# A change to a kernel

A Trainium2 kernel in raw Bass. Each change is traced through the code before it is run; then its result is given, and at the end why.

## The inputs

From the reference program:

~~~python
kernel_name = 'mk_metaformer_d1_conv_nchw128_r2_7d71d3'
_drawn_inputs = setup_inputs
def setup_inputs(seed: int=0):
    np.random.seed(seed)
    _w = jnp.asarray
    def _rec_inputs():
        import jax
        import jax.numpy as jnp
        _gk = jax.random.key(seed)
        x = 7.22e-05 + 1 * jax.random.normal(jax.random.fold_in(_gk, 1), (16, 64, 32, 32), jnp.float32)
        return x
    x = _rec_inputs()
    def _L0_conv_setup():
        import jax, jax.numpy as jnp
        import numpy as np
        from jax import lax
        def _conv2d_nchw(x, w, pad_h):
            return lax.conv_general_dilated(x, w, window_strides=(1, 1), padding=((pad_h, pad_h), (0, 0)), dimension_numbers=('NCHW', 'OIHW', 'NCHW'))
        key = jax.random.key(seed)
        ks = jax.random.split(key, 7)
        B, C, S, W = (16, 64, 32, 32)
        NH = 64
        return {'image': jax.random.normal(ks[0], (B, C, S, W), dtype=jnp.float32), 'w_itos': jax.random.normal(ks[1], (4 * NH, C, 3, 1), dtype=jnp.float32) * 0.05, 'b_itos': jax.random.normal(ks[2], (4 * NH,), dtype=jnp.float32) * 0.05, 'w_stos': jax.random.normal(ks[3], (4 * NH, NH, 3, 1), dtype=jnp.float32) * 0.05, 'b_stos': jax.random.normal(ks[4], (4 * NH,), dtype=jnp.float32) * 0.05, 'h0': jax.random.normal(ks[5], (NH, W, 1), dtype=jnp.float32), 'c0': jax.random.normal(ks[6], (NH, W, 1), dtype=jnp.float32)}
    _L0_conv_all = _L0_conv_setup()
    _L0_conv_in = {k: v for k, v in _L0_conv_all.items() if k in ('w_itos', 'b_itos', 'w_stos', 'b_stos', 'h0', 'c0')}
    del _L0_conv_all
    def _L0_ffn_setup():
        import jax, jax.numpy as jnp
        import numpy as np
        B, S, D, E, H, O, K = (256, 1024, 64, 32, 256, 64, 8)
        key = jax.random.key(seed)
        k0, k1, k2, k3 = jax.random.split(key, 4)
        x = jax.random.normal(k0, (B, S, D), dtype=jnp.float32)
        gate_w = jax.random.normal(k1, (E, D), dtype=jnp.float32) * (1.0 / np.sqrt(D))
        gate_b = jnp.zeros((E,), dtype=jnp.float32)
        weight1 = jax.random.uniform(k2, (E, D + 1, H), dtype=jnp.float32, minval=-1.0, maxval=1.0) * (1.0 / np.sqrt(D + 1))
        weight2 = jax.random.uniform(k3, (E, H + 1, O), dtype=jnp.float32, minval=-1.0, maxval=1.0) * (1.0 / np.sqrt(H + 1))
        return {'x': x, 'gate_w': gate_w, 'gate_b': gate_b, 'weight1': weight1, 'weight2': weight2}
    _L0_ffn_all = _L0_ffn_setup()
    _L0_ffn_in = {k: v for k, v in _L0_ffn_all.items() if k in ('gate_w', 'gate_b', 'weight1', 'weight2')}
    del _L0_ffn_all
    return {'x': x, 'L0_conv_w_itos': _L0_conv_in['w_itos'], 'L0_conv_b_itos': _L0_conv_in['b_itos'], 'L0_conv_w_stos': _L0_conv_in['w_stos'], 'L0_conv_b_stos': _L0_conv_in['b_stos'], 'L0_conv_h0': _L0_conv_in['h0'], 'L0_conv_c0': _L0_conv_in['c0'], 'L0_ffn_gate_w': _L0_ffn_in['gate_w'], 'L0_ffn_gate_b': _L0_ffn_in['gate_b'], 'L0_ffn_weight1': _L0_ffn_in['weight1'], 'L0_ffn_weight2': _L0_ffn_in['weight2']}
def setup_inputs(seed=0):
    import zlib
    import numpy as np
    out = dict(_drawn_inputs(seed))
    spreads = {'L0_ffn_gate_b': (0.0, 0.1)}
    factors = {'L0_conv_b_stos': 3.137,
     'L0_ffn_gate_w': 8.0,
     'L0_ffn_weight1': 8.0,
     'L0_ffn_weight2': 8.0}
    for name, (base, spread) in spreads.items():
        noise = np.random.default_rng([zlib.crc32(name.encode()), seed]).standard_normal(out[name].shape)
        drawn = base * np.exp(spread * noise) if base else spread * noise
        out[name] = jnp.asarray(drawn.astype(out[name].dtype))
    for name, factor in factors.items():
        out[name] = (out[name] * factor).astype(out[name].dtype)
    return out
~~~

## The kernel

This version passes the check below. Parts that the changes do not touch are left out, as marked.

~~~python
from contextlib import ExitStack
import concourse.bass as bass
from concourse import mybir
F32 = mybir.dt.float32
F16 = mybir.dt.float16
ACT = mybir.ActivationFunctionType
ALU = mybir.AluOpType
AX = mybir.AxisListType
B, C, S, W = 16, 64, 32, 32
E, K, H = 32, 8, 256
NB = B // 2
HALF_E = E // 2
COLS = NB * W
RT = 4
TOK = RT * W
NT = S // RT
NG = NB // 2
QUAD = 4
GATES = 4 * C
LAST = S - 1
GATE_ORDER = (3, 2, 0, 1)
O, F, I, G = range(4)
# ... lines 23 to 31 left out
YS = 4
DMA = 16
BN = 6
MARK = 3.0e38
X_LOADS = ((0, 1), (1, 2), (2, 4), (4, 8))
# ... lines 37 to 42 stand in the diff
def metaformer(nc, x, w_itos, b_itos, w_stos, b_stos, h0, c0, gate_w, gate_b, w1, w2, out, scratch0, scratch1):
    ctx = ExitStack()
    with ctx:
        def sb(name, shape, dt=F32):
            return ctx.enter_context(nc.sbuf_tensor(name, shape, dt))
        def sem(name):
            return ctx.enter_context(nc.semaphore(name))
# ... lines 50 to 52 left out
        w_mean = sb("w_mean", [128, 2, 2])
        h_first = sb("h_first", [128, W])
        c_first = sb("c_first", [128, W])
        w_stack = sb("w_stack", [128, 2, N_TAPS, 128])
        w_hi = sb("w_hi", [128, N_TAPS, GATES], F16)
# ... lines 58 to 66 stand in the diff
        b1_rows = sb("b1_rows", [128, H])
        row_expert = sb("row_expert", [128, E // 4, E])
        w2s = sb("w2s", [128, E, 2, C])
        b2_rows = sb("b2_rows", [E, C])
        b2 = sb("b2", [C, E])
        xc = sb("xc", [128, NB, NT, TOK])
# ... lines 73 to 75 left out
        r0t = sb("r0t", [B, 2, TOK])
        rb_xr = sb("rb_xr", [128, 2, NB * TOK])
        rb = rb_xr[:, 0, :].rearrange("p (b t) -> p b t", b=NB)
        xr = rb_xr[:, 1, :].rearrange("p (s b w) -> p s b w", s=RT, b=NB)
        x_split = sb("x_split", [128, 2, 2, RT * COLS], F16)
        x_hi, x_lo = ([x_split[:, p, m, :].rearrange("p (s c) -> p s c", s=RT) for p in range(2)] for m in range(2))
        h_hi = [sb(f"h_hi{p}", [128, NB, PAD], F16) for p in range(2)]
        h_lo = [sb(f"h_lo{p}", [128, NB, PAD], F16) for p in range(2)]
# ... lines 84 to 87 left out
        xtok = sb("xtok", [128, NT, B, C])
# ... lines 89 to 91 left out
        r1t = sb("r1t", [B, TOK])
        rbf = sb("rbf", [128, NG, TOK])
        lgr = sb("lgr", [128, 2, NG, TOK])
        lg = sb("lg", [128, NG, NT, TOK])
        cands = sb("cands", [128, NG, 2 * K])
        top = sb("top", [128, NG, K])
        top_e = sb("top_e", [128, NG, K])
        gb_max = sb("gb_max", [128, NG])
        gb_sub = sb("gb_sub", [128, NG])
        esum = sb("esum", [128, NG])
        rsum = sb("rsum", [128, NG])
        pooled = sb("pooled", [128, NG, C])
        pmean = sb("pmean", [128, NG])
        tail_room = sb("tail_room", [128, NG * NT * TOK])
        exps = [tail_room[:, NT * TOK * g:NT * TOK * g + NT * TOK] for g in range(NG)]
        marked = x_split[:, :, :, :].rearrange("p a m k -> p (a m k)").bitcast(F32).rearrange("p (g k) -> p g k", g=2)
        ys = [tail_room[:, NT * TOK * b:NT * TOK * b + NT * TOK] for b in range(4)] + \
            [xtok[:, 2 + b, :, :].rearrange("p b c -> p (b c)") for b in range(4)]
        hid = xtok[:, 0:2, :, :].rearrange("p a b c -> p (a b c)").rearrange("p (q h) -> p q h", h=H)
        hid_t = rb_xr[:, :, :].rearrange("p a (q k j) -> p (a q) k j", k=2, j=128)
        pick_t = rb_xr[:, :, :].rearrange("p a (t e) -> p a t e", e=128)
        pool_t = w_stack[:, :, :, :].rearrange("p a n k -> p (a n k)")[:, 0:HALF_E * E].rearrange("p (e i) -> p e i", i=E)
# ... lines 114 to 128 stand in the diff
        O_BANKS, OT_BANKS, OB_BANK = psum[0:2], psum[4:6], psum[0]
        Y_BANKS = psum[6:8] + psum[2:4] + [psum[1]] + psum[4:6] + [psum[0]]
        def ps_weights(n):
            return psum[W_BANKS[n]][:, GATES * (n % 2 if n < 2 else (n - 3) % 2 if n > 2 else 0):][:, 0:GATES]
        s_const = sem("s_const")
        s_pool_room = sem("s_pool_room")
        s_conv_w_in = sem("s_conv_w_in")
        s_gate_w_in = sem("s_gate_w_in")
        s_bias_kept = sem("s_bias_kept")
        s_gate_centered = sem("s_gate_centered")
        s_gate_turned = sem("s_gate_turned")
        s_gate_kept = sem("s_gate_kept")
        s_raw_logits = sem("s_raw_logits")
# ... lines 142 to 145 left out
        s_w_turned = sem("s_w_turned")
        s_w_hi = sem("s_w_hi")
        s_w_lo = sem("s_w_lo")
        s_bias_in = sem("s_bias_in")
        s_bias_sum = sem("s_bias_sum")
# ... lines 151 to 157 stand in the diff
        s_x0_in = [sem(f"s_x0_in{k}") for k in range(2)]
        s_x_turned = sem("s_x_turned")
        s_x_stats = sem("s_x_stats")
        s_x_var = sem("s_x_var")
        s_r0 = sem("s_r0")
        s_r0_turned = sem("s_r0_turned")
# ... lines 164 to 191 left out
        s_r1_kept = sem("s_r1_kept")
        s_r1_stored = sem("s_r1_stored")
        s_rbf_in = sem("s_rbf_in")
        s_logits = sem("s_logits")
        s_scaled_logits = sem("s_scaled_logits")
# ... lines 197 to 209 left out
        s_pick = [sem(f"s_pick{g}") for g in range(NG)]
# ... lines 211 to 223 left out
        s_o_n = sem("s_o_n")
        s_y = sem("s_y")
        s_y_sum = sem("s_y_sum")
# ... lines 227 to 231 left out
        block = ctx.enter_context(nc.Block())
        @block.sync
        def _(q):
            def load_x(u, halves):
                for h in halves:
                    q.dma_start(xc[half(h), :, u, :], x_cm[h, :, :, u * TOK:u * TOK + TOK]).then_inc(s_x[u], DMA)
            def load_later(n):
# ... lines 239 to 242 left out
                some = slice(E // 4 * m, E // 4 * m + E // 4)
                if n % 2 == 0:
                    q.dma_start(w1s[half(m % 2), E // 4 * (m // 2):E // 4 * (m // 2) + E // 4, :],
# ... lines 246 to 249 left out
            def spread_r0(u):
# ... lines 251 to 253 left out
                wait(q, s_xr, 2 * (u - 1))
                for h in range(2):
                    q.dma_start(rb[half(h), :, :], scratch0[u % 2].rearrange("(b h) t -> h b t", h=2)[h]
                                .partition_broadcast(C)).then_inc(s_rb_in, DMA)
            def spread_r1(u):
                q.wait_ge(s_r1_kept, u + 1)
                wait(q, s_rbf_in, QUAD * DMA * u)
# ... lines 261 to 269 stand in the diff
                q.dma_start(w_rows[:, 0, n, :], w[0:128].rearrange("o c k one -> o (c k one)")).then_inc(s_conv_w_in, DMA)
            load_x(1, (0, 1))
            for h in range(2):
                q.dma_start(h_first[half(h), :], h0.rearrange("c w one -> c (w one)")).then_inc(s_init_in, DMA)
                q.dma_start(c_first[half(h), :], c0.rearrange("c w one -> c (w one)")).then_inc(s_init_in, DMA)
            for h in range(2):
# ... lines 276 to 284 stand in the diff
            for k in range(4):
                q.dma_start(b1_rows[E * k:E * k + E // 4, :], w1[E // 4 * k:E // 4 * k + E // 4, C, :]).then_inc(s_b1_in, DMA)
            load_x(3, (0, 1))
            spread_r0(1)
            for t in range(NT):
# ... lines 290 to 294 left out
                    load_later(t if t < 2 else 2 * t - 1)
            for b in range(NB):
                q.wait_ge(s_y_sum, 2 * b + 2)
                q.dma_start(out_cm[0, :, b, :], ys[b][half(0), :]).then_inc(s_out[0], DMA)
            for h in range(2):
# ... lines 300 to 306 stand in the diff
                            base=0, pattern=[[-1, 128]], channel_multiplier=1).then_inc(s_const, 1)
            p.memset(pow_exp[:, :], -0.5).then_inc(s_const, 1)
            for par in range(2):
                p.memset(h_hi[par][:, :, :], 0.0).then_inc(s_const, 1)
                p.memset(h_lo[par][:, :, :], 0.0).then_inc(s_const, 1)
            p.memset(x_hi[1][:, RT - 1, :], 0.0).then_inc(s_const, 1)
            p.memset(x_lo[1][:, RT - 1, :], 0.0).then_inc(s_const, 1)
            def residual(t, i):
                n = RT * t + i
                p.wait_ge(s_h_lo, n + 2)
                here = xc[:, :, t, W * i:W * i + W]
                p.tensor_tensor(here, here, h32[:, i % 2, :].rearrange("p (b w) -> p b w", w=W), ALU.add) \
                    .then_inc(s_x1, 1)
            def scale_rows(u, k):
                p.wait_ge(s_rb_in, 2 * DMA * u)
                p.wait_ge(s_x_lo, 2 * u + k - 1)
                toks = slice(2 * W * k, 2 * W * k + 2 * W)
                p.tensor_tensor(xr[:, 2 * k:2 * k + 2, :, :], xc[:, :, u, toks].rearrange("p b (s w) -> p s b w", w=W),
                                rb[:, :, toks].rearrange("p b (s w) -> p s b w", w=W), ALU.mult).then_inc(s_xr, 1)
            def lo_of_x(u, k):
                p.wait_ge(s_x_hi, 2 * u + k + 1)
                rows = slice(2 * k, 2 * k + 2)
                p.tensor_tensor(x_lo[u % 2][:, rows, :], xr[:, rows, :, :].rearrange("p s b w -> p s (b w)"),
                                x_hi[u % 2][:, rows, :], ALU.subtract).then_inc(s_x_lo, 1)
# ... lines 331 to 337 left out
            def rsqrt1(u):
                p.wait_ge(s_x1_var, 4 * u + 4)
                wait(p, s_r1_turned, u - 1)
                p.tensor_tensor(r1[:, u % 2, :], v1[:, 3, :], pow_exp[:, :], ALU.pow).then_inc(s_r1, 1)
            def scale_tokens(u, k):
                p.wait_ge(s_r1, u + 1)
                p.wait_ge(s_xtok, 2 * u + 2)
                here = xtok[:, u, 8 * k:8 * k + 8, :]
                p.tensor_tensor(here, here, r1[:, u % 2, 8 * k:8 * k + 8].unsqueeze(2).to_broadcast([128, 8, C]),
                                ALU.mult).then_inc(s_xtok_scaled, 1)
            p.wait_ge(s_const, 3)
            for k in range(2):
                p.wait_ge(s_x_var, 4 * k + 4)
                part = slice(8 * k, 8 * k + 8)
                p.tensor_tensor(r0[:, 0, part], v0[:, 3, part], pow_exp[:, part], ALU.pow).then_inc(s_r0, 1)
            p.wait_ge(s_bias_in, 4 * DMA)
            p.tensor_tensor(b_rows[:, 0, :], b_rows[:, 0, :], b_rows[:, 1, :], ALU.add).then_inc(s_bias_sum, 1)
            p.wait_ge(s_bias_sum, 1)
            p.wait_ge(s_init_in, 4 * DMA)
            p.tensor_copy(cell[:, 0, :].rearrange("p (b w) -> p b w", w=W),
                          c_first[:, :].unsqueeze(1).to_broadcast([128, NB, W])).then_inc(s_first_cell, 1)
            p.wait_ge(s_h_hi, 1)
            p.tensor_tensor(h_lo[0][:, :, 1:W + 1], h_first[:, :].unsqueeze(1).to_broadcast([128, NB, W]),
                            h_hi[0][:, :, 1:W + 1], ALU.subtract).then_inc(s_h_lo, 1)
# ... lines 362 to 394 left out
            for k in range(2):
                p.wait_ge(s_x1_var, 4 * NT + 4 * k)
                part = slice(8 * k, 8 * k + 8)
# ... lines 398 to 402 left out
            tokens = lg[:, 1, :, :].rearrange("p t k -> p (t k)")
            p.tensor_tensor(tokens, tokens, exps[1], ALU.subtract).then_inc(s_pick[1], 1)
        @block.scalar
        def _(a):
            def hi_of_x0():
                for k in range(2):
                    a.wait_ge(s_x0_turned, k + 1)
                    a.activation(x_hi[0][:, :, 4 * W * k:4 * W * k + 4 * W].rearrange("p s (b w) -> p s b w", w=W),
                                 ps_t[k][:, :].rearrange("p (b s w) -> p s b w", s=RT, w=W), ACT.Copy) \
                        .then_inc(s_x_hi, 1)
            def hi_of_x(u, k):
                a.wait_ge(s_xr, 2 * (u - 1) + k + 1)
                rows = slice(2 * k, 2 * k + 2)
                a.activation(x_hi[u % 2][:, rows, :], xr[:, rows, :, :].rearrange("p s b w -> p s (b w)"), ACT.Copy) \
                    .then_inc(s_x_hi, 1)
            def hi_part(slot, par):
                a.activation(h_hi[par][:, :, 1:W + 1], h32[:, slot, :].rearrange("p (b w) -> p b w", w=W), ACT.Copy) \
                    .then_inc(s_h_hi, 1)
            def step(n):
# ... lines 422 to 424 left out
                if n == LAST:
                    a.activation(pmean[:, :], pow_exp[:, 0:NG], ACT.Exp).then_inc(s_exp_table, 1)
                    return
                a.wait_ge(s_pre[I], n + 1)
                wait(a, s_ig, 2 * n)
# ... lines 430 to 442 left out
            def keep_tokens(u):
                for k in range(2):
                    a.wait_ge(s_x1_turned, 2 * u + k + 1)
                    a.activation(xtok[:, u, 8 * k:8 * k + 8, :].rearrange("p b c -> p (b c)"), ps_t[k][:, :], ACT.Copy) \
                        .then_inc(s_xtok, 1)
            def keep_r0t(u):
                a.wait_ge(s_r0_turned, u)
                wait(a, s_r0_stored, DMA * (u - 2))
                a.activation(r0t[:, u % 2, :], ps_r[0:B, 0:TOK], ACT.Copy).then_inc(s_r0_kept, 1)
            def keep_r1t(u):
                a.wait_ge(s_r1_turned, u + 1)
                wait(a, s_r1_stored, DMA * u)
# ... lines 455 to 462 stand in the diff
                a.dma_start(w_rows[:, 1, n, :], w[128:256].rearrange("o c k one -> o (c k one)")).then_inc(s_conv_w_in, DMA)
            a.wait_ge(s_const, 3)
            a.activation(pmean[:, :], pow_exp[:, 0:NG], ACT.Sigmoid).then_inc(s_table, 1)
            a.wait_ge(s_conv_w_in, 4 * DMA)
# ... lines 467 to 471 left out
            a.activation(w_mean[:, :, :], w_sum[:, :, :], ACT.Copy, scale=-1.0 / C).then_inc(s_w_mean, 1)
# ... lines 473 to 478 left out
            def hi_of_weights(n):
                a.wait_ge(s_w_turned, W_READY[n])
                a.activation(w_hi[:, n, :], ps_weights(n), ACT.Copy).then_inc(s_w_hi, 1)
# ... lines 482 to 485 left out
            a.activation(h_hi[0][:, :, 1:W + 1], h_first[:, :].unsqueeze(1).to_broadcast([128, NB, W]), ACT.Copy) \
# ... lines 487 to 491 left out
            a.activation(bias[:, :], pre[G][:, 0:4], ACT.Copy).then_inc(s_bias_kept, 1)
            a.wait_ge(s_bias_kept, 1)
            for t in range(NT):
# ... lines 495 to 504 left out
                    hi_of_x(t + 1, 1)
                else:
                    keep_logits(NT - 2)
                step(RT * t + 3)
# ... lines 509 to 519 stand in the diff
                a.wait_ge(s_top, 2 * g + 2)
                a.activation(gb_max[:, g:g + 1], top[:, g, 0:1], ACT.Identity, bias=gbias[:, :]).then_inc(s_sub, 1)
                a.wait_ge(s_sub, 2 * g + 1)
                a.activation(gb_sub[:, g:g + 1], gb_max[:, g:g + 1], ACT.Identity, bias=gbias[:, :], scale=-1.0) \
                    .then_inc(s_sub, 1)
                a.wait_ge(s_sub, 2 * g + 2)
                tokens = lg[:, g, :, :].rearrange("p t k -> p (t k)")
# ... lines 527 to 530 left out
            def keep_picks(g):
                if g > 1:
                    a.wait_ge(s_pooled, g - 1)
                for k in range(2):
                    a.wait_ge(s_picks_turned, 2 * g + k + 1)
                    a.activation(pick_t[:, g % 2, 4 * k:4 * k + 4, :].rearrange("p t e -> p (t e)"),
                                 PICK_BANKS[2 * (g % 2) + k][:, :], ACT.Copy).then_inc(s_picks_kept, 1)
# ... lines 538 to 542 left out
            for g in range(1, NG):
                keep_picks(g)
            a.wait_ge(s_rsum, NG)
# ... lines 546 to 548 left out
            for r in range(2):
                a.activation(pool_t[half(r), :, 0:B].rearrange("p (a n) i -> p a n i", a=2),
                             PT_BANK[0:C, :].rearrange("p (i a r n) -> p r a n i", a=2, r=2, n=E // 4)[:, r, :, :, :],
                             ACT.Copy).then_inc(s_pool_t, 1)
# ... lines 553 to 556 left out
            for m in range(2):
                a.wait_ge(s_o_img, m + 1)
                a.activation(o_img[:, 4 * C * m:4 * C * m + 4 * C], O_BANKS[m][:, 0:4 * C], ACT.Copy) \
                    .then_inc(s_o_img_kept, 1)
            for b in range(NB):
                a.wait_ge(s_y_sum, 2 * b + 2)
                a.dma_start(out_cm[1, :, b, :], ys[b][half(1), :]).then_inc(s_out[1], DMA)
        @block.vector
        def _(v):
            def variances(st, var, s_var, done, eps):
                v.tensor_tensor(var[:, 0, :], st[:, :, 1], st[:, :, 4], ALU.subtract).then_inc(s_var, 1)
                v.scalar_tensor_tensor(var[:, 1, :], st[:, :, 2], C * eps, st[:, :, 5], ALU.add, ALU.add) \
                    .then_inc(s_var, 1)
                v.wait_ge(s_var, done + 1)
                v.scalar_tensor_tensor(var[:, 2, :], var[:, 0, :], 0.25, var[:, 0, :], ALU.mult, ALU.mult) \
                    .then_inc(s_var, 1)
                v.wait_ge(s_var, done + 3)
                v.scalar_tensor_tensor(var[:, 3, :], var[:, 1, :], 1.0 / C, var[:, 2, :], ALU.mult, ALU.add) \
                    .then_inc(s_var, 1)
            def stats0(u, banks, k, a=0, z=8):
                v.wait_ge(s_x_turned, 2 * u + k + 1)
                for b in range(a, z):
                    ins = v.bn_stats(st0[:, u % 2, 8 * k + b, :], banks[k][:, C * b:C * b + C])
                if z == 8:
                    ins.then_inc(s_x_stats, 1)
            def variances0(u):
                v.wait_ge(s_x_stats, 2 * u + 2)
                wait(v, s_r0, u + 1)
                variances(st0[:, u % 2, :, :], v0, s_x_var, 4 * u + 4, EPS_CONV)
            def scale_tokens0(k):
                v.wait_ge(s_r0, k + 1)
                v.tensor_tensor(xtok[:, 0, 8 * k:8 * k + 8, :], ps_t[k][:, :].rearrange("p (b c) -> p b c", c=C),
                                r0[:, 0, 8 * k:8 * k + 8].unsqueeze(2).to_broadcast([128, 8, C]), ALU.mult) \
                    .then_inc(s_x0_scaled, 1)
            def lo_of_x0(k):
                v.wait_ge(s_x_hi, k + 1)
                cols = slice(4 * W * k, 4 * W * k + 4 * W)
                v.tensor_tensor(x_lo[0][:, :, cols].rearrange("p s (b w) -> p s b w", w=W),
                                ps_t[k][:, :].rearrange("p (b s w) -> p s b w", s=RT, w=W),
                                x_hi[0][:, :, cols].rearrange("p s (b w) -> p s b w", w=W), ALU.subtract) \
                    .then_inc(s_x_lo, 1)
            def lo_part(n, slot, par):
                v.wait_ge(s_h_hi, n + 2)
                v.tensor_tensor(h_lo[par][:, :, 1:W + 1], h32[:, slot, :].rearrange("p (b w) -> p b w", w=W),
                                h_hi[par][:, :, 1:W + 1], ALU.subtract).then_inc(s_h_lo, 1)
            def new_state(n):
# ... lines 603 to 605 left out
                wait(v, s_cell, n)
                wait(v, s_x1, n - 1)
                v.tensor_tensor(h32[:, par, :], cell[:, par, :], pre[O][:, 0:COLS], ALU.mult).then_inc(s_h32, 1)
            def new_cell(n):
                par = n % 2
                v.wait_ge(s_sg_f, n + 1)
                v.tensor_tensor(pre[F][:, 0:COLS], pre[F][:, 0:COLS], cell[:, par, :], ALU.mult).then_inc(s_fc, 1)
                v.wait_ge(s_sg_i, n + 1)
                v.wait_ge(s_th_g, n + 1)
                for h in range(2):
                    v.tensor_tensor(ig[half(h), :], sg_i[half(1 - h), :], pre[G][half(1 - h), 0:COLS], ALU.mult) \
# ... lines 617 to 619 left out
                v.tensor_tensor(cell[:, 1 - par, :], pre[F][:, 0:COLS], ig[:, :], ALU.add).then_inc(s_cell, 1)
            def best_early(g):
                v.wait_ge(s_scaled_logits, EARLY)
                v.max(cands[:, g, 0:K], lg[:, g, 0:EARLY, :].rearrange("p t k -> p (t k)")).then_inc(s_early, 1)
            def stats1(u, a, b):
                v.wait_ge(s_xtok, 2 * u + 2)
                for k in range(a, b):
                    ins = v.bn_stats(st1[:, k, :], xtok[:, u, k, :])
                if b == B:
                    ins.then_inc(s_x1_stats, 1)
            def variances1(u, count):
                v.wait_ge(s_x1_stats, count)
                wait(v, s_r1, u)
                variances(st1, v1, s_x1_var, 4 * u, EPS_FFN)
# ... lines 634 to 641 stand in the diff
            for k in range(2):
                stats0(0, ps_t, k)
                v.wait_ge(s_x_stats, k + 1)
                part = slice(8 * k, 8 * k + 8)
                variances(st0[:, 0, part, :], v0[:, :, part], s_x_var, 4 * k, EPS_CONV)
# ... lines 647 to 652 left out
            lo_of_x0(0)
            lo_of_weights(H_TAPS[2])
            lo_of_x0(1)
            for k in range(2):
                stats0(1, psum[6:8], k)
# ... lines 658 to 675 stand in the diff
                    variances0(2)
                if i == 0 and 0 < t and u - 1 < NT:
                    variances0(u - 1)
                if i == 1 and t > 0:
                    stats1(t - 1, 8, 12)
# ... lines 681 to 715 left out
            v.tensor_tensor(pre[O][:, 0:COLS], cell[:, LAST % 2, :], pre[O][:, 0:COLS], ALU.mult).then_inc(s_last_h, 1)
            v.wait_ge(s_last_h, 1)
            here = xc[:, :, NT - 1, W * (RT - 1):W * RT]
            v.tensor_tensor(here, here, pre[O][:, 0:COLS].rearrange("p (b w) -> p b w", w=W), ALU.add) \
                .then_inc(s_last_x1, 1)
            best_early(NG - 1)
            wait(v, s_r1, NT - 1)
            for k in range(2):
                v.wait_ge(s_x1_turned, 2 * NT - 1 + k)
                for b in range(8):
                    ins = v.bn_stats(st1[:, 8 * k + b, :], ps_t[k][:, C * b:C * b + C])
                ins.then_inc(s_x1_stats, 1)
                v.wait_ge(s_x1_stats, NT + k)
                part = slice(8 * k, 8 * k + 8)
                variances(st1[:, part, :], v1[:, :, part], s_x1_var, 4 * (NT - 1 + k), EPS_FFN)
            def tokens(g):
                return lg[:, g, :, :].rearrange("p t k -> p (t k)")
            def best(g):
                v.wait_ge(s_r1_spread, g + 1)
                v.tensor_tensor(lg[:, g, NT - 2:NT, :], lgr[:, :, g, :],
                                RB_BANKS[g][:, 0:2 * TOK].rearrange("p (m t) -> p m t", t=TOK), ALU.mult) \
                    .then_inc(s_last_logits, 1)
                v.wait_ge(s_last_logits, g + 1)
                v.max(cands[:, g, K:2 * K], lg[:, g, EARLY:NT, :].rearrange("p t k -> p (t k)")).then_inc(s_top, 1)
# ... lines 740 to 744 left out
            def pick(g):
                v.wait_ge(s_exp, g + 1)
                v.wait_ge(s_marked, {0: 1, 2: 3, 3: 4}[g])
                v.scalar_tensor_tensor(tokens(g), marked[:, g % 2, :], MARK, exps[g], ALU.is_ge, ALU.mult) \
# ... lines 749 to 754 left out
            v.wait_ge(s_raw_logits, 2)
            v.wait_ge(s_scaled_logits, NT - 2)
            v.wait_ge(s_early, NG)
# ... lines 758 to 768 left out
            v.wait_ge(s_rsum, NG)
            for g in range(NG):
                v.wait_ge(s_pooled, g + 1)
                v.tensor_scalar(pooled[:, g, :], POOL_BANKS[g][:, 0:C], rsum[:, g:g + 1], None, ALU.mult) \
                    .then_inc(s_centered, 1)
                v.wait_ge(s_centered, 3 * g + 1)
                v.tensor_reduce(pmean[:, g:g + 1], pooled[:, g, :], AX.X, ALU.add).then_inc(s_centered, 1)
                v.wait_ge(s_centered, 3 * g + 2)
                v.scalar_tensor_tensor(pooled[:, g, :], pmean[:, g:g + 1].to_broadcast([128, C]), -1.0 / C,
                                       pooled[:, g, :], ALU.mult, ALU.add).then_inc(s_centered, 1)
# ... lines 779 to 782 left out
            for m in range(2):
                v.wait_ge(s_o_turned, m + 1)
                experts = slice(HALF_E * m, HALF_E * m + HALF_E)
                v.tensor_tensor(o_t[:, :, experts].rearrange("p i (q j) -> p i q j", j=QUAD),
                                OT_BANKS[m][0:C, :].rearrange("p (q j i) -> p i q j", q=4, j=QUAD)[:, 0:B, :, :],
# ... lines 788 to 802 stand in the diff
            def turn(out_, in_, rows):
                return pe.transpose(out_, in_, ident[0:rows, 0:rows])
            def products(gates, passes, first, s_done=None):
                for m, (w, tap, data) in enumerate(passes):
                    for gate in gates:
                        for h in range(2):
                            to = half(1 - h) if gate in SWAPPED else half(h)
                            ins = pe.matmul(pre[gate][to, 0:COLS], w[half(h), tap, C * GATE_ORDER[gate]:][:, 0:C],
                                            data[half(h)], start=first and m == 0,
                                            stop=s_done is not None and m == len(passes) - 1)
                        if s_done is not None and m == len(passes) - 1:
                            ins.then_inc(s_done[gate], 1)
# ... lines 815 to 837 left out
            def turn_in(banks, image):
                for k in range(2):
                    for b in range(4):
                        ins = turn(banks[k][:, 128 * b:128 * b + 128], image(4 * k + b), 128)
                    ins.then_inc(s_x_turned, 1)
            def turn_r0(u):
                pe.wait_ge(s_r0, u + 2)
                turn(ps_r[0:B, 0:TOK], r0[:, u % 2, :], 128).then_inc(s_r0_turned, 1)
            def turn_x1(u):
# ... lines 847 to 849 left out
                wait(pe, s_xtok, 2 * u)
                for k in range(2):
                    pe.wait_ge(s_x_stats, min(2 * (u + AHEAD) + k + 1, 2 * NT))
                    for b in range(4):
                        ins = turn(ps_t[k][:, 128 * b:128 * b + 128], xc[:, 4 * k + b, u, :], 128)
                    ins.then_inc(s_x1_turned, 1)
            def logits(u):
                if u < NT - 1:
# ... lines 858 to 865 stand in the diff
                turn(ps_r[0:B, 0:TOK], r1[:, u % 2, :], 128).then_inc(s_r1_turned, 1)
            def inside(t, i):
                if i == 1 and t == 0:
                    pe.wait_ge(s_x_stats, 4)
                    turn_r0(1)
                if i == 0 and t > 1:
                    if t + 1 < NT:
# ... lines 873 to 884 stand in the diff
                    turn_r0(2)
            def between(t, i):
                if i == 0 and t == 0:
                    pe.wait_ge(s_x[2], 2 * DMA)
                    turn_in(ps_t, lambda b: xc[:, b, 2, :])
# ... lines 890 to 900 stand in the diff
                if i == 2 and t + AHEAD < NT:
                    wait(pe, s_xtok, 2 * t)
                    pe.wait_ge(s_x_stats, 2 * (t + AHEAD))
                    pe.wait_ge(s_x[t + AHEAD], 2 * DMA)
                    turn_in(ps_t, lambda b: xc[:, b, t + AHEAD, :])
            pe.wait_ge(s_const, 2)
            for k in range(2):
                pe.wait_ge(s_x0_in[k], 2 * DMA)
                for b in range(4):
                    ins = turn(ps_t[k][:, 128 * b:128 * b + 128], xc[:, 4 * k + b, 0, :], 128)
                ins.then_inc(s_x_turned, 1)
            def turn_weights(n):
                w, tap = W_TAPS[n]
                for m in range(2):
                    rows = w_rows[:, m, 1, tap:3 * C:3] if w else w_stack[:, m, n, 0:C]
                    for d in range(2):
                        ins = pe.matmul(ps_weights(n)[half(d), 128 * m:128 * m + 128], rows, ident[:, :], start=True, stop=True)
                ins.then_inc(s_w_turned, 1)
            def turn_x0(k):
                pe.wait_ge(s_x0_scaled, k + 1)
                for b in range(4):
                    ins = turn(ps_t[k][:, 128 * b:128 * b + 128],
                               xtok[:, 0, 8 * k + 2 * b:8 * k + 2 * b + 2, :].rearrange("p b c -> p (b c)"), 128)
                ins.then_inc(s_x0_turned, 1)
# ... lines 925 to 932 left out
            turn_in(psum[6:8], lambda b: xc[:, b, 1, :])
            turn_x0(1)
            pe.wait_ge(s_bias_sum, 1)
            turn(pre[G][:, 0:4], b_rows[:, 0, :], 4).then_inc(s_bias_turned, 1)
# ... lines 937 to 950 left out
                pe.wait_ge(s_sg_i, n + 1)
                rows_of_x(n + 1, (O, I) if n + 1 < LAST else (O,))
            state(LAST, (O,))
            turn_x1(NT - 1)
# ... lines 955 to 961 stand in the diff
            def stay_busy(count):
                for _ in range(count):
                    turn(IDLE_BANK[:, 0:128], ident[:, :], 128)
            pe.wait_ge(s_r1_kept, NT - 2)
# ... lines 966 to 971 stand in the diff
                pe.wait_ge(s_r1, NT + g // 2)
                spread(g, NT - 1).then_inc(s_r1_spread, 1)
            stay_busy(22)
            def turn_picks(g):
                pe.wait_ge(s_pick[g], 1)
                if g == 1:
                    pe.wait_ge(s_last_logits, NG)
                wait(pe, s_picks_kept, 2 * (g - 1))
                for k in range(2):
                    for m in range(4):
                        ins = turn(PICK_BANKS[2 * (g % 2) + k][:, 128 * m:128 * m + 128], lg[:, g, 4 * k + m, :], 128)
                    ins.then_inc(s_picks_turned, 1)
            def pool(g):
                pe.wait_ge(s_picks_kept, 2 * g + 2)
                pe.wait_ge(s_xtok_scaled, 2 * NT)
# ... lines 987 to 993 stand in the diff
            stay_busy(7)
            pool(0)
            stay_busy(7)
            turn_picks(1)
# ... lines 998 to 1000 left out
            for g in range(1, NG):
# ... lines 1002 to 1004 left out
            def first_bias(m):
                for k in range(4):
                    pe.matmul(HID_BANKS[k][:, H * m:H * m + H],
                              row_expert[E * k:E * k + E // 4, QUAD * m:QUAD * m + QUAD, :].rearrange("p j i -> p (j i)"),
                              b1_rows[E * k:E * k + E // 4, :], start=m == 0, stop=False)
            for g in range(NG):
                if g == NG - 1:
                    first_bias(0)
                pe.wait_ge(s_centered, 3 * g + 3)
                ins = turn(PT_BANK[0:C, 128 * g:128 * g + 128], pooled[:, g, :], 128)
            ins.then_inc(s_pooled_turned, 1)
# ... lines 1016 to 1018 left out
            for a in range(2):
                for m in range(2):
                    for r in range(2):
                        k = 2 * a + r
                        for j in range(QUAD):
                            e = E // 4 * a + QUAD * m + j
                            ins = pe.matmul(HID_BANKS[k][E * j:E * j + E, H * m:H * m + H], pool_t[half(r), e, :],
                                            w1s[half(r), e, :], start=False, stop=m == 1)
                        if m == 1:
                            ins.then_inc(s_hidden, 1)
            for k in range(4):
                pe.wait_ge(s_gelu, k + 1)
                for m in range(4):
                    ins = turn(HT_BANKS[k][:, 128 * m:128 * m + 128],
                               hid[:, 2 * k + m // 2, m % 2::2], 128)
                ins.then_inc(s_hid_turned, 1)
            for q in range(E // QUAD):
                if q % 2 == 0:
                    pe.wait_ge(s_hid_t, q // 2 + 1)
                for k in range(2):
                    for j in range(QUAD):
                        ins = pe.matmul(O_BANKS[q // 4][E * j:E * j + E, C * (q % 4):C * (q % 4) + C],
                                        hid_t[:, q, k, E * j:E * j + E], w2s[:, QUAD * q + j, k, :],
                                        start=q % 4 + k == 0, stop=q % 4 == 3 and k == 1)
                if q % 4 == 3:
                    ins.then_inc(s_o_img, 1)
            for m in range(2):
                pe.wait_ge(s_o_img_kept, m + 1)
                for q in range(4):
                    ins = turn(OT_BANKS[m][0:C, 128 * q:128 * q + 128], o_img[:, C * (4 * m + q):][:, 0:C], 128)
                ins.then_inc(s_o_turned, 1)
            pe.wait_ge(s_o_t, 2)
            for g in range(NG):
# ... lines 1052 to 1070 stand in the diff
    import numpy as np
    import concourse.bacc as bacc
    from concourse.bass_utils import run_bass_kernel_spmd
    nc = bacc.Bacc("TRN2", target_bir_lowering=False, num_devices=1)
    arrays, args = {}, []
# ... lines 1076 to 1080 left out
    args.append(nc.dram_tensor("scratch0", (2, B, TOK), F32, kind="Internal").ap())
    args.append(nc.dram_tensor("scratch1", (B, TOK), F32, kind="Internal").ap())
# ... lines 1083 to 1085 left out
~~~

## The check

Each version is built for the chip and then run in the instruction-level simulator with its race detector on. The run must end, and the outputs must be finite and agree with the reference within bounds. A version can fail by a data race, a semaphore race, a deadlock, NaN or inf, wrong values, a read of memory that it has not written, or a refusal by the build. The simulator fills memory that was never written with NaN and refuses most reads of bytes that still belong to an earlier tile. The race detector takes semaphore waits and drains, with what follows from them, as order. Queue order serves between TensorE's matmuls and transposes, except in the row-tile case below; on another engine it does not order a compute instruction's write after an earlier compute instruction's read, whatever the distance. It also counts as data races, when nothing orders them, two engines on one PSUM bank and 32-partition quadrant, reads included; two matmuls from different row tiles of one tiling mode into one bank and quadrant; and two Pool instructions in which different Q7 cores both read or both write the same 16 partitions, the cores being counted from each operand's start partition. A wait on an engine's compute instruction covers its earlier compute instructions. Most reads of SBUF or PSUM bytes last written under another tensor's name are refused, padding included.

## Change 1, to the kernel above

~~~diff
--- before.py
+++ after.py
@@ -37,6 +37,8 @@
 AHEAD = 3
 def half(h):
     return slice(C * h, C * h + C)
+def image(g, q):
+    return 2 * (QUAD * (g // 2) + q) + g % 2
 def wait(eng, sem, value):
     if value > 0:
         eng.wait_ge(sem, value)
@@ -58,9 +60,9 @@
         w_lo = sb("w_lo", [128, N_TAPS, GATES], F16)
         b_rows = sb("b_rows", [4, 2, 2 * C])
         bias = sb("bias", [128, 4])
-        gw_rows = sb("gw_rows", [2 * E, 2 * C])
-        gw_mean = sb("gw_mean", [2 * E, 1])
-        gw = sb("gw", [128, 2 * E])
+        gw_rows = sb("gw_rows", [E, 2 * C])
+        gw_mean = sb("gw_mean", [E, 1])
+        gw = sb("gw", [128, E])
         gbias = sb("gbias", [128, 1])
         pow_exp = sb("pow_exp", [128, B])
         w1s = sb("w1s", [128, HALF_E, H])
@@ -114,15 +116,17 @@
         o_img = h32[:, :, :].rearrange("p a k -> p (a k)")
         o_t = lgr[0:C, 0, :, :].rearrange("p g (i e) -> p (g i) e", e=E)
         o_n = sg_i[:, :].rearrange("p (g c) -> p g c", c=C)
-        psum = [ctx.enter_context(nc.psum_tensor(f"ps{i}", [128, 512], F32)) for i in range(8)]
+        psum = [ctx.enter_context(nc.psum_tensor(f"ps{i}", [128, 512], F32)) for i in range(6)]
+        ps_end = ctx.enter_context(nc.psum_tensor("ps_end", [128, 2, 512], F32))
+        psum = psum + [ps_end[:, a, :] for a in range(2)]
         pre = psum[0:4]
         ps_t = psum[4:6]
-        ps_lg, ps_r = psum[6], psum[7]
+        ps_lg, ps_r = ps_end[:, :, 0:2 * TOK], psum[7][:, 256:]
         W_BANKS, W_READY = (0, 0, 1, 2, 2), (2, 2, 3, 5, 5)
         PICK_BANKS = psum[4:6] + psum[0:2]
-        RB_BANKS = psum[1], psum[3], psum[7], psum[0]
-        POOL_BANKS = psum[6], psum[3], psum[7], psum[2]
-        IDLE_BANK = psum[2]
+        RB_BANKS = psum[1], psum[3], psum[2], psum[0]
+        POOL_BANKS = psum[6], psum[7], psum[2], psum[3]
+        IDLE_BANK = psum[7]
         PT_BANK = psum[6]
         HID_BANKS = psum[0:2] + psum[4:6]
         HT_BANKS = psum[2:4] + psum[6:8]
@@ -151,7 +155,6 @@
         s_bias_turned = sem("s_bias_turned")
         s_table = sem("s_table")
         s_expert_w_in = sem("s_expert_w_in")
-        s_gate_zeroed = sem("s_gate_zeroed")
         s_init_in = sem("s_init_in")
         s_first_cell = sem("s_first_cell")
         s_x = [sem(f"s_xload{u}") for u in range(NT)]
@@ -261,9 +264,10 @@
                 q.dma_start(scratch1[:, :], r1t[:, :]).then_inc(s_r1_stored, DMA)
                 q.wait_ge(s_r1_stored, DMA * (u + 1))
                 wait(q, s_scaled_logits, u)
-                r_g = scratch1.rearrange("(g q) t -> q g t", q=QUAD)
+                r_g = scratch1.rearrange("(m q a) t -> q m a t", m=2, a=2)
                 for k in range(QUAD):
-                    q.dma_start(rbf[E * k:E * k + E, :, :], r_g[k].partition_broadcast(E)).then_inc(s_rbf_in, DMA)
+                    q.dma_start(rbf[E * k:E * k + E, :, :].rearrange("p (m a) t -> p m a t", a=2),
+                                r_g[k].partition_broadcast(E)).then_inc(s_rbf_in, DMA)
             for k in range(2):
                 q.dma_start(xc[0:C, 4 * k:4 * k + 4, 0, :], x_cm[0, :, 4 * k:4 * k + 4, 0:TOK]).then_inc(s_x0_in[k], DMA)
             for n, w in enumerate((w_itos, w_stos)):
@@ -276,9 +280,8 @@
                 for n, b in enumerate((b_itos, b_stos)):
                     q.dma_start(b_rows[:, n, half(h)], b.rearrange("(g c) -> g c", c=C)).then_inc(s_bias_in, DMA)
             load_x(2, (0, 1))
-            q.wait_ge(s_gate_zeroed, 1)
             for h in range(2):
-                q.dma_start(gw_rows[E * h:E * h + E, C * h:C * h + C], gate_w).then_inc(s_gate_w_in, DMA)
+                q.dma_start(gw_rows[:, half(h)], gate_w).then_inc(s_gate_w_in, DMA)
             for k in range(QUAD):
                 q.dma_start(gbias[E * k:E * k + E, :], gate_b.unsqueeze(1)).then_inc(s_gate_w_in, DMA)
             q.dma_start(b2_rows[:, :], w2[:, H, :]).then_inc(s_gate_w_in, DMA)
@@ -300,7 +303,6 @@
                 q.wait_ge(s_out[h], NB * DMA)
         @block.gpsimd
         def _(p):
-            p.memset(gw_rows[:, :], 0.0).then_inc(s_gate_zeroed, 1)
             p.memset(ident[:, :], 0.0).then_inc(s_const, 1)
             p.wait_ge(s_const, 1)
             p.affine_select(out=ident[:, :], in_=ident[:, :], compare_op=ALU.not_equal, fill=1.0,
@@ -455,8 +457,8 @@
                 a.activation(r1t[:, :], ps_r[0:B, 0:TOK], ACT.Copy).then_inc(s_r1_kept, 1)
             def keep_logits(u):
                 a.wait_ge(s_logits, u + 1)
-                a.activation(lgr[:, u % 2, :, :].rearrange("p g t -> p (g t)"), ps_lg[:, :], ACT.Copy) \
-                    .then_inc(s_raw_logits, 1)
+                a.activation(lgr[:, u % 2, :, :].rearrange("p (m a) t -> p a m t", a=2),
+                             ps_lg.rearrange("p a (m t) -> p a m t", t=TOK), ACT.Copy).then_inc(s_raw_logits, 1)
             for k in range(2):
                 a.dma_start(xc[C:2 * C, 4 * k:4 * k + 4, 0, :], x_cm[1, :, 4 * k:4 * k + 4, 0:TOK]).then_inc(s_x0_in[k], DMA)
             for n, w in enumerate((w_itos, w_stos)):
@@ -509,11 +511,11 @@
                 if t == 0:
                     keep_r0t(2)
                     hi_of_x(1, 1)
+            keep_logits(NT - 1)
             for k in range(4):
                 rows = slice(E * k, E * k + E)
                 a.activation(row_expert[rows, :, :], ident[rows, E * k:E * k + E // 4].unsqueeze(2).to_broadcast([E, E // 4, E]),
                              ACT.Copy).then_inc(s_row_expert, 1)
-            keep_logits(NT - 1)
             a.wait_ge(s_x1_stats, NT + 1)
             keep_tokens(NT - 1)
             def exponentials(g):
@@ -634,8 +636,9 @@
             def scale_logits(u):
                 v.wait_ge(s_logits, u + 1)
                 v.wait_ge(s_rbf_in, QUAD * DMA * (u + 1))
-                v.tensor_tensor(lg[:, :, u, :], ps_lg[:, :].rearrange("p (g t) -> p g t", t=TOK), rbf[:, :, :],
-                                ALU.mult).then_inc(s_scaled_logits, 1)
+                v.tensor_tensor(lg[:, :, u, :].rearrange("p (m a) t -> p a m t", a=2),
+                                ps_lg.rearrange("p a (m t) -> p a m t", t=TOK),
+                                rbf[:, :, :].rearrange("p (m a) t -> p a m t", a=2), ALU.mult).then_inc(s_scaled_logits, 1)
             def lo_of_weights(n):
                 v.wait_ge(s_w_hi, W_READY[n])
                 v.tensor_tensor(w_lo[:, n, :], ps_weights(n), w_hi[:, n, :], ALU.subtract).then_inc(s_w_lo, 1)
@@ -658,18 +661,15 @@
             variances0(1)
             def center_gate():
                 v.wait_ge(s_gate_w_in, (2 + QUAD + 1) * DMA)
-                v.tensor_reduce(gw_mean[:, :], gw_rows[:, :], AX.X, ALU.add).then_inc(s_gate_centered, 1)
+                v.tensor_reduce(gw_mean[:, :], gw_rows[:, 0:C], AX.X, ALU.add).then_inc(s_gate_centered, 1)
                 v.wait_ge(s_gate_centered, 1)
                 v.tensor_scalar(gw_mean[:, :], gw_mean[:, :], 1.0 / C, None, ALU.mult).then_inc(s_gate_centered, 1)
                 v.wait_ge(s_gate_centered, 2)
-                for h in range(2):
-                    blk = gw_rows[E * h:E * h + E, C * h:C * h + C]
-                    v.tensor_scalar(blk, blk, gw_mean[E * h:E * h + E, :], None, ALU.subtract) \
-                        .then_inc(s_gate_centered, 1)
+                v.tensor_scalar(gw_rows[:, :], gw_rows[:, :], gw_mean[:, :], None, ALU.subtract).then_inc(s_gate_centered, 1)
             def keep_gate():
                 v.wait_ge(s_gate_turned, 1)
-                v.tensor_copy(gw[:, :], ps_lg[:, 256:256 + 2 * E]).then_inc(s_gate_kept, 1)
-                v.tensor_copy(b2[:, :], ps_lg[0:C, 384:384 + E]).then_inc(s_gate_kept, 1)
+                v.tensor_copy(gw[:, :], psum[6][:, 256:256 + E]).then_inc(s_gate_kept, 1)
+                v.tensor_copy(b2[:, :], psum[6][0:C, 384:384 + E]).then_inc(s_gate_kept, 1)
             def between(t, i):
                 u = t + AHEAD
                 if i == 2 and t == 0:
@@ -788,15 +788,14 @@
                                 b2[:, experts].rearrange("p (q j) -> p q j", j=QUAD).unsqueeze(1)
                                 .to_broadcast([C, B, 4, QUAD]), ALU.add).then_inc(s_o_t, 1)
             v.wait_ge(s_o_blocks, 1)
-            for a, z in ((0, 1), (1, NG)):
+            for a, z in ((0, 2), (2, NG)):
                 v.tensor_tensor(o_n[:, a:z, :], OB_BANK[:, C * a:C * z].rearrange("p (g c) -> p g c", c=C),
                                 rsum[:, a:z].unsqueeze(2).to_broadcast([128, z - a, C]), ALU.mult).then_inc(s_o_n, 1)
             for n in range(2 * NB):
                 b, k = n // 2, n % 2
-                g, m = b // 2, b % 2
-                done = 4 * g + 2 * k + m
-                v.wait_ge(s_y, done + 1)
-                v.tensor_tensor(ys[b][:, 512 * k:512 * k + 512], Y_BANKS[done % 8][:, :],
+                m, q = b // QUAD, b % QUAD
+                v.wait_ge(s_y, 8 * m + (QUAD * k + q if m == 0 else 2 * q + k) + 1)
+                v.tensor_tensor(ys[b][:, 512 * k:512 * k + 512], Y_BANKS[QUAD * k + q][:, :],
                                 xc[:, b, 4 * k:4 * k + 4, :].rearrange("p t k -> p (t k)"), ALU.add).then_inc(s_y_sum, 1)
         @block.tensor
         def _(pe):
@@ -858,8 +857,10 @@
                     wait(pe, s_scaled_logits, u)
                 else:
                     pe.wait_ge(s_raw_logits, 1)
-                for j in range(2):
-                    ins = pe.matmul(ps_lg[C * j:C * j + C, :], gw[:, :], xc[:, j::2, u, :], start=True, stop=True)
+                for q in range(QUAD):
+                    for a in range(2):
+                        ins = pe.matmul(ps_lg[E * q:E * q + E, a, :], gw[half(a), :], xc[half(a), q::QUAD, u, :],
+                                        start=True, stop=True)
                 ins.then_inc(s_logits, 1)
             def turn_r1(u):
                 pe.wait_ge(s_r1, u + 1)
@@ -873,12 +874,14 @@
                         pe.wait_ge(s_r0_kept, t + 1)
                     else:
                         pe.wait_ge(s_r1_kept, t - 2)
+                    wait(pe, s_scaled_logits, t - 2)
                     turn_r1(t - 2)
                 if i == 2 and 0 < t and t + 2 < NT:
                     if t < 2:
                         pe.wait_ge(s_r0_kept, t + 1)
                     else:
                         pe.wait_ge(s_r1_kept, t - 1)
+                    wait(pe, s_scaled_logits, t - 1)
                     turn_r0(t + 2)
                 if i == 3 and t == 0:
                     pe.wait_ge(s_r0_kept, 1)
@@ -890,11 +893,12 @@
                 if i == 0 and t > 0:
                     turn_x1(t - 1)
                 if i == 3 and t == 0:
-                    pe.wait_ge(s_gate_centered, 4)
-                    turn(ps_lg[:, 256:256 + 2 * E], gw_rows[:, :], 2 * E)
-                    turn(ps_lg[0:C, 384:384 + E], b2_rows[:, :], E).then_inc(s_gate_turned, 1)
+                    pe.wait_ge(s_gate_centered, 3)
+                    turn(psum[6][:, 256:256 + E], gw_rows[:, :], E)
+                    turn(psum[6][0:C, 384:384 + E], b2_rows[:, :], E).then_inc(s_gate_turned, 1)
                 if i == 1 and t > 1:
                     pe.wait_ge(s_gate_kept, 2)
+                    pe.wait_ge(s_r1_kept, t - 1)
                     logits(t - 2)
                 if i == 2 and t == NT - 1:
                     logits(NT - 2)
@@ -955,7 +959,7 @@
             logits(NT - 1)
             def spread(g, u):
                 for q in range(QUAD):
-                    c = QUAD * g + q
+                    c = image(g, q)
                     ins = pe.matmul(RB_BANKS[g][E * q:E * q + E, TOK * (u % 2):TOK * (u % 2) + TOK],
                                     r1[:, u % 2, c:c + 1].to_broadcast([128, E]), ident[:, :], start=True, stop=True)
                 return ins
@@ -966,6 +970,7 @@
             pe.wait_ge(s_r1, NT - 1)
             for g in range(NG):
                 spread(g, NT - 2)
+            pe.wait_ge(s_raw_logits, 2)
             for g in range(NG):
                 if g % 2 == 0:
                     stay_busy(7)
@@ -987,7 +992,7 @@
                 for m in range(NT):
                     for k in range(QUAD):
                         ins = pe.matmul(POOL_BANKS[g][E * k:E * k + E, 0:C], pick_t[:, g % 2, m, E * k:E * k + E],
-                                        xtok[:, m, QUAD * g + k, :], start=m == 0,
+                                        xtok[:, m, image(g, k), :], start=m == 0,
                                         stop=m == NT - 1)
                 ins.then_inc(s_pooled, 1)
             turn_picks(0)
@@ -1052,19 +1057,21 @@
                 ins = turn(OB_BANK[:, C * g:C * g + C],
                            o_t[:, QUAD * g:QUAD * g + QUAD, :].rearrange("p i e -> p (i e)"), C)
             ins.then_inc(s_o_blocks, 1)
-            for n in range(0, 2 * NB, 2):
-                g, k = n // 4, n // 2 % 2
-                if k == 0 and g < 2:
-                    pe.wait_ge(s_o_n, g + 1)
-                if n >= 8:
-                    pe.wait_ge(s_y_sum, 4 * g - 5 + k)
+            def add_y(m, k, q):
+                rows = slice(E * q, E * q + E)
+                for a in range(2):
+                    ins = pe.matmul(Y_BANKS[QUAD * k + q][half(a), :], o_n[rows, 2 * m + a, :],
+                                    lg[rows, 2 * m + a, 4 * k:4 * k + 4, :].rearrange("p t k -> p (t k)"),
+                                    start=True, stop=True)
+                ins.then_inc(s_y, 1)
+            for k in range(2):
+                pe.wait_ge(s_o_n, k + 1)
                 for q in range(QUAD):
-                    m, h = q // 2, q % 2
-                    rows = slice(E * q, E * q + E)
-                    ins = pe.matmul(Y_BANKS[(n + m) % 8][half(h), :], o_n[rows, g, :],
-                                    lg[rows, g, 4 * k:4 * k + 4, :].rearrange("p t k -> p (t k)"), start=True, stop=True)
-                    if h == 1:
-                        ins.then_inc(s_y, 1)
+                    add_y(0, k, q)
+            for q in range(QUAD):
+                for k in range(2):
+                    pe.wait_ge(s_y_sum, 2 * q + k + 1)
+                    add_y(1, k, q)
 _INS = ["x", "L0_conv_w_itos", "L0_conv_b_itos", "L0_conv_w_stos", "L0_conv_b_stos", "L0_conv_h0", "L0_conv_c0",
         "L0_ffn_gate_w", "L0_ffn_gate_b", "L0_ffn_weight1", "L0_ffn_weight2"]
 def kernel(**inputs):
~~~

### Trace

Step 1. Hunks in order.
- `image(g, q)` is added: image 2(4(g//2)+q)+g%2.
- `gw_rows`, `gw_mean` and `gw` shrink to 32 rows or columns.
- Banks 6 and 7 become one tensor `ps_end`. `ps_lg` is columns 0:256 of both, `ps_r` is bank 7 from column 256. `RB_BANKS`, `POOL_BANKS` and `IDLE_BANK` change.
- `s_gate_zeroed`, its memset and its wait go.
- The `rbf` loads, `keep_logits`, `scale_logits`, `center_gate` and `keep_gate` are re-indexed. `keep_logits(NT - 1)` moves before `row_expert`.
- `o_n` is split 2+2, and the y order changes on VectorE and TensorE.
- `logits` becomes 8 matmuls of K=64, M=32. Waits are added before `turn_r1`, `turn_r0`, `logits` and the second spread pass.
- `spread` and `pool` use `image`.

Step 2. Gate weights. Two DMAs fill `gw_rows[:, half(h)]`, all 32x128 elements, so the lost memset leaves nothing unwritten. The load count is 2+4+1, as waited. The mean sums columns 0:64, is scaled by 1/64, and is subtracted from all 128; the increments are 1, 2, 3 and TensorE waits 3. The transpose gives [128,32], both halves holding the gate. It goes to `psum[6]` columns 256:288, b2 to 384:416. `keep_gate` reads the same places, and `logits(0)` waits `s_gate_kept` 2.

Step 3. Image mapping. `xc` half h, block b is numbered as image 2b+h (`"(b h) t -> h b t"`). In `logits`, q and a take `xc[half(a), q::QUAD, u, :]`: b = q and q+4, that is m = 0 and 1, 256 columns (m t). With g = 2m+a the image is 2(4m+q)+a = `image(g, q)`. `rbf` takes `"(m q a) t -> q m a t"`: image 8m+2q+a, the same. `spread` column c and `xtok[:, m, image(g, k), :]` agree. After pooling only slot order 4g+k matters until the output, and `o_n[32q.., 2m+a]` goes to half a of b = 4m+q, which matches `xc[:, b, ...]`. The values hold.

Step 4. Operand forms. `scale_logits` has three free dims (a, m, t), as does `lo_of_x0` on the same engine; one input is in PSUM. ScalarE reads three free dims. The Trainium skill's page of advanced engine details states that one instruction may read several PSUM banks. Each matmul writes 256 columns of one bank. The 64x32 tile form also occurs in the hidden-layer matmuls (`pool_t[half(r), e, :]`).

Step 5. Row tiles. Does any bank and quadrant see two row tiles of one mode? In `logits`, a=0 (rows 0-63) writes only bank 6, a=1 (rows 64-127) only bank 7. The turns into `ps_r` are K=128, another mode. In `add_y` a bank index 4k+q always has row tile 32q, for both m. No pair is found.

Step 6. Bank 7 is now shared by `ps_r` and `ps_lg`, so ScalarE, VectorE and TensorE all meet in quadrant 0.
- t=2, i=0: `turn_r1(0)` waits `s_r0_kept` 3, so the readout of `turn_r0(3)` is over. i=1: `logits(0)` waits `s_r1_kept` 1, so `keep_r1t(0)` is over. VectorE reads only after `s_logits` 1, after that ScalarE read. i=2: `turn_r0(4)` waits `s_scaled_logits` 1, which ends the VectorE read.
- t=5, i=0: `turn_r1(3)` waits scaled 3, covering `logits(2)`. i=1: `logits(3)` waits kept 4. i=2: `turn_r0(7)` waits scaled 4.
- t=6 has no `turn_r0`. t=7, i=0: `turn_r1(5)` waits kept 5 and scaled 5, covering `logits(4)`. i=1: `logits(5)` waits kept 6. i=2: `logits(6)` waits scaled 6. `logits(7)` waits raw 1.
Each change of owner has a semaphore. At t=0, `turn_r0(1)` follows `s_x_stats` 4, which ends the reads of image block 1.

Step 7. Can the new waits lock? At inside(t,2) TensorE needs `scale_logits(t-2)`; at between(t,1) it needs `keep_r1t(t-2)`. The places of those calls on VectorE and ScalarE are in left-out lines, and so is the place of `inside` within a step. What is printed: the old code already waited on `s_r1_kept` t-1 at inside(t,2), and at between(7,2) `logits(6)` already waits scaled 6, that is `scale_logits(5)`. ScalarE's `keep_logits(NT - 2)` stands before step 31, so VectorE must reach `scale_logits(5)` without anything of step 31. The new waits are up to about a step earlier than these. No cycle follows from printed lines, but the margin cannot be read; this remains the open risk.

Step 8. Tail banks.
- `spread(2, ...)` now writes `psum[2]` = `pre[I]`. Its last reader is the sigmoid of step LAST-1; the loop's `pe.wait_ge(s_sg_i, n + 1)` ends at LAST, and `rows_of_x` for LAST writes only O.
- `stay_busy` writes bank 7. The added `pe.wait_ge(s_raw_logits, 2)` precedes its first call, ending `keep_logits(7)`. ScalarE reaches that call after `logits(7)`, already issued by TensorE, so no cycle appears.
- `pool(0)` writes bank 6 after `s_picks_kept` 2, later on ScalarE than `keep_logits(7)`.
- `pool(2)` and `pool(3)` write banks 2 and 3, read by `best`; `turn_picks(1)` waits `s_last_logits` NG first.

Step 9. `pool(1)` now writes bank 7, also the idle bank. Would a later `stay_busy` overwrite columns 0:64 before VectorE reads them? The printed calls all precede `turn_picks(1)`. The line `for g in range(1, NG):` is followed by three unseen lines, among which must be `pool(g)`. No printed call falls between, so only an unseen one could do harm. `PT_BANK`, bank 6, is written after `s_centered` 3, past the read of `POOL_BANKS[0]`.

Step 10. y order. For m=0 TensorE raises `s_y` at 4k+q+1; for m=1 at 8+2q+k+1. VectorE waits exactly these. Trips: n=0 waits 1, n=1 (b=0, k=1) waits 5, n=8 waits 9, n=15 waits 16. Reuse: `add_y(1, k, q)` waits `s_y_sum` 2q+k+1, which is the sum of b=q, k on the same bank. For k=0 the banks are 6, 7, 2, 3, whose hidden-layer reads ended with `s_hid_t` 4. For k=1 `s_o_n` 2 has ended the read of `OB_BANK`, `psum[0]`; banks 1, 4 and 5 ended with `s_o_img_kept` 2 and `s_o_t` 2. Groups 0 and 1 of `o_n` are ready at `s_o_n` 1, and m=1 starts after 2.

Step 11. Weighing. No certain fault was found. The riskiest new access is `logits` writing bank 7 beside the `ps_r` readout, closed by `pe.wait_ge(s_r1_kept, t - 1)` and, in the other direction, by `wait(pe, s_scaled_logits, t - 1)`. The remaining doubt is a deadlock from these waits against unseen call positions, then an unseen idle transpose after `pool(1)`. The forecast is a pass.

Verdict before the run: it passes the check (chance of passing: 75 in 100).

### Result

The version passed the check. It also gave the right result on a Trainium2 chip.

## Why change 1 passed

A near version failed with a data race:

~~~text
PsumBankConflict: PSUM bank conflict (core 0): DVE READ(ps_end) and the earlier PE WRITE(ps_end) both use PSUM bank 7, partitions 0-31, and nothing orders them: the earlier instruction is PE instruction #1360 and engine DVE is only synchronized with PE instructions through #1299.
Prior Instruction I-3635 :  PE Matmult wait:S[s_r0]>=6 out=[dt.float32@ps_end_set+768:[[1024, 16], [1, 128]]] in=[dt.float32@ident_set:[[128, 128], [1, 128]], dt.float32@r0_set:[[32, 128], [1, 16]]] start_tensor_calc=True stop_tensor_calc=True is_transpose=True tile_size=(128, 32) tile_position=(0, 0)  update:S[s_r0_turned]++1
[cut]
~~~

From that version to this one (the hunks that bear on the fault; 4 others are left out):

~~~diff
--- before.py
+++ after.py
@@ -875,4 +875,5 @@
                     else:
                         pe.wait_ge(s_r1_kept, t - 2)
+                    wait(pe, s_scaled_logits, t - 2)
                     turn_r1(t - 2)
                 if i == 2 and 0 < t and t + 2 < NT:
@@ -881,4 +882,5 @@
                     else:
                         pe.wait_ge(s_r1_kept, t - 1)
+                    wait(pe, s_scaled_logits, t - 1)
                     turn_r0(t + 2)
                 if i == 3 and t == 0:
@@ -897,4 +899,5 @@
                 if i == 1 and t > 1:
                     pe.wait_ge(s_gate_kept, 2)
+                    pe.wait_ge(s_r1_kept, t - 1)
                     logits(t - 2)
                 if i == 2 and t == NT - 1:
~~~

The change gives bank 7 two uses: `ps_lg`, now `ps_end[:, :, 0:2 * TOK]`, fills its columns 0:256 and `psum[7][:, 256:]` holds `ps_r`. Before the change `ps_lg` was bank 6 alone and `ps_r` bank 7, so separate banks protected the same calls. The columns are disjoint, but the PSUM skill page's rule, which the checker applies too, goes by bank and 32-partition quadrant, reads included. `ps_r` fills partitions 0-15, so it meets the logits in quadrant 0.

The near version's message shows this. The transpose waits `s_r0` >= 6, so `u + 2` = 6 and it is `turn_r0(4)`, issued at t=2, i=2; output offset 768 is 512+256, the start of `ps_r`. The VectorE read is likely `scale_logits(0)`, the reader of the logits issued at i=1; the message does not name it. VectorE knew TensorE only through #1299, and nothing made #1360 wait for that read. Here `wait(pe, s_scaled_logits, t - 1)` gives 1 at t=2, so the read ends before the transpose starts. `wait(pe, s_scaled_logits, t - 2)` does the same before `turn_r1`, and `pe.wait_ge(s_r1_kept, t - 1)` keeps `logits` off the ScalarE readout. The near version lacks all three waits; removing any one of them alone: not run.

The trace in hindsight. The forecast was right. Step 6 decided it: it treated `ps_r` and `ps_lg` as sharing bank 7 and found `turn_r0(4)` held by `s_scaled_logits` 1, the ordering whose absence the near version's message reports. Step 7 rested on left-out places of `scale_logits` and `keep_r1t`, and the pass settles its deadlock doubt for the simulator and, by the chip run, there too. Step 9 assumed what the unseen lines of the `range(1, NG)` loop hold; the pass shows no conflict from an idle transpose there.

To carry over. When two values that had separate PSUM banks come to share one, even in disjoint columns, check every change of writer and reader in each shared quadrant for a semaphore in both directions.
